# A change to a kernel

A Trainium2 kernel in Tile. Each change is traced through the code before it is run; then its result is given, and at the end why.

## The inputs

From the reference program:

~~~python
kernel_name = 'mk_sandwich_d1_jaxref_r4_adb6c4'
~~~

The reference program's inputs, by name, type and shape:

~~~text
L0_attn_hidden_states: float32 [4, 1024, 256]
L0_attn_attention_mask: float32 [4, 256]
L0_attn_rel_embeddings: float32 [128, 256]
L0_attn_Wq: float32 [256, 256]
L0_attn_bq: float32 [256]
L0_attn_Wk: float32 [256, 256]
L0_attn_bk: float32 [256]
L0_attn_Wv: float32 [256, 256]
L0_attn_bv: float32 [256]
L0_attn_Wo: float32 [256, 256]
L0_attn_bo: float32 [256]
L0_attn_ln_scale: float32 [256]
L0_attn_ln_bias: float32 [256]
L0_ffn_W1: float32 [8, 256, 1024]
L0_ffn_b1: float32 [8, 1024]
L0_ffn_W2: float32 [8, 1024, 256]
L0_ffn_b2: float32 [8, 256]
L0_ffn_Wr: float32 [256, 8]
L0_ffn_br: float32 [8]
~~~

## The kernel

This version passes the check below. Parts that the changes do not touch are left out, as marked.

~~~python
import math
from contextlib import ExitStack
import concourse.bass as bass
import concourse.tile as tile
from concourse import mybir
from concourse._compat import with_exitstack
F32 = mybir.dt.float32
AF = mybir.ActivationFunctionType
ALU = mybir.AluOpType
AX = mybir.AxisListType
PSUM = bass.MemoryType.PSUM
DRAM = bass.MemoryType.DRAM
P = 128
B, S, C = 4, 1024, 256
NH, D = 16, 16
HP = 32
NG = 4
GH = 4
NT = S // P
NTOK = B * S
SPAN = 64
E, FF = 8, 1024
NFC = FF // P
KC = C // P
W = 512
WIN = 3 * P
TW = 255
TC, TP = P, P
HI, LO = 55, 455
QB = 4
# ... lines 31 to 36 left out
SLOTS = E * NTOK + NTOK
I32 = mybir.dt.int32
SCALE = 1.0 / math.sqrt(D * 3)
# ... lines 40 to 47 left out
):
# ... lines 49 to 51 left out
    const = ctx.enter_context(tc.tile_pool(name="const", bufs=1))
    small = ctx.enter_context(tc.tile_pool(name="small", bufs=4))
    ident = const.tile([P, P], F32, name="ident")
# ... lines 55 to 57 left out
    hbm = ctx.enter_context(tc.tile_pool(name="hbm", bufs=1, space=DRAM))
    x1h = hbm.tile([NTOK + P, C], F32, name="x1h")
    x1a = hbm.tile([NTOK - S, C], F32, name="x1a")
    lists = hbm.tile([SLOTS, 1], I32, name="lists")
    b1h = hbm.tile([E, P, NFC], F32, name="b1h")
    dh = hbm.tile([E, C], F32, name="dh")
    rt = ctx.enter_context(tc.tile_pool(name="rt", bufs=1))
    def stats(agg, src):
        st = small.tile([P, 6], F32, name="st")
# ... lines 67 to 74 left out
    def normalize(dst, src, agg, rs, i):
        nc.vector.tensor_scalar(dst, src, agg[:, i, 0:1], rs[:, i : i + 1], ALU.subtract, ALU.mult)
    with ExitStack() as ax:
        wts = ax.enter_context(tc.tile_pool(name="wts", bufs=1))
        wq = wts.tile([P, KC, NG * P], F32, name="wq")
        wk = wts.tile([P, KC, NG * P], F32, name="wk")
        wv = wts.tile([P, KC, C], F32, name="wv")
        wo = wts.tile([P, KC, C], F32, name="wo")
        tab = wts.tile([P, NG, 2, TW + 1], F32, name="tab")
        bias = wts.tile([P, NG, 3], F32, name="bias")
        keep = wts.tile([P, 2], F32, name="keep")
        obb = wts.tile([P, 4, C], F32, name="obb")
        mask = wts.tile([P, 2, P], F32, name="mask")
        m4 = wts.tile([P, QB, P], F32, name="m4")
        p_u = ax.enter_context(tc.tile_pool(name="p_u", bufs=7, space=PSUM))
        p_v = ax.enter_context(tc.tile_pool(name="p_v", bufs=1, space=PSUM))
        xin = ax.enter_context(tc.tile_pool(name="xin", bufs=3))
# ... lines 92 to 104 stand in the diff
            agg = small.tile([P, NT, 2], F32, name="agg")
            for n in range(2):
                stats(agg[:, n, :], xt[:, n, :])
            begun[b, t] = xt, agg, rsqrt(agg, 2, 1e-5)
        def prep1(b, t):
            xt, agg, rs = begun[b, t]
            for n in range(2):
                normalize(xt[:, n, :], xt[:, n, :], agg, rs, n)
            begun[b, t] = xt
        def prep2(b, t):
            xt = begun.pop((b, t))
            if t == 0:
                xT[b] = xts.tile([P, KC, S], F32, name="xT")
            pm = unit()
            for n in range(2):
                for k in range(KC):
# ... lines 121 to 126 stand in the diff
            nc.sync.dma_start(out=xrh[r0 : r0 + 2 * P, :].rearrange("(t p) c -> p t c", p=P), in_=xt)
        wr = rt.tile([P, KC, E], F32, name="wr")
        brb = rt.tile([P, E], F32, name="brb")
        iota = rt.tile([P, E], F32, name="iota")
        ebase = rt.tile([P, E], F32, name="ebase")
        ones_m = rt.tile([P, P], F32, name="ones_m")
        before = rt.tile([P, P], F32, name="before")
        ids = rt.tile([P, B * NT], I32, name="ids")
        count = rt.tile([P, E], F32, name="count")
        rb = rt.tile([P, E * NFC], F32, name="rb")
        drow = rt.tile([E, C], F32, name="drow")
        dsum = rt.tile([P, C], F32, name="dsum")
        four = rt.tile([P, E], F32, name="four")
        num_e = rt.tile([P, E], F32, name="num_e")
# ... lines 141 to 161 stand in the diff
            nc.gpsimd.memset(dsum, 0.0)
            for e in range(E):
                nc.vector.tensor_reduce(four[:, e : e + 1], ident[:, e::HP], AX.X, ALU.add)
            nc.vector.tensor_scalar(num_e, iota, float(E), None, ALU.add)
# ... lines 166 to 257 stand in the diff
                        pm, lhsT=posk[:, g * P : (g + 1) * P], rhs=hot[:, n, :], start=True, stop=True
# ... lines 259 to 329 stand in the diff
            gs, ts = slice(g * P, (g + 1) * P), slice(t, t + 512)
            if (n, what) not in proj:
                for m in ("q",) if what == "q" else ("k", "k_hi"):
                    proj[n, m] = qkp.tile([P, S - 2 * P if m == "k_hi" else S], F32, name=m)
            w = wq if what == "q" else wk
            pm = unit()
            for kc in range(KC):
                nc.tensor.matmul(pm, lhsT=w[:, kc, gs], rhs=xT[b][:, kc, ts], start=(kc == 0), stop=(kc == KC - 1))
            if what == "q":
                nc.scalar.activation(proj[n, "q"][:, ts], pm, AF.Identity, bias=bias[:, g, 0:1], scale=SCALE)
            else:
                tl = min(t + 512, S - 2 * P)
                nc.scalar.activation(
                    proj[n, "k_hi"][:, t:tl], pm[:, : tl - t], AF.Identity, bias=bias[:, g, 1:2], scale=keep[:, 0:1]
                )
                nc.scalar.activation(proj[n, "k"][:, ts], pm, AF.Identity, bias=bias[:, g, 2:3], scale=keep[:, 1:2])
        vals = {}
        def values(b, t):
            if t == 0:
                vals[b] = []
                for g in range(NG):
                    v = vp.tile([P, NT, GH, VW], F32, name="v")
                    nc.gpsimd.memset(v[:, :, :, D:], 0.0)
                    nc.gpsimd.memset(v[:, :, :, D : D + 1], 1.0)
                    vals[b].append(v)
            pm = unit()
            for j in range(2):
                for kc in range(KC):
                    nc.tensor.matmul(
                        pm[:, j * C : (j + 1) * C], lhsT=xT[b][:, kc, (t + j) * P : (t + j + 1) * P],
                        rhs=wv[:, kc, :], start=(kc == 0), stop=(kc == KC - 1),
                    )
            for j in range(2):
                for g in range(NG):
                    nc.vector.tensor_tensor(
                        vals[b][g][:, t + j, :, :D],
                        pm[:, j * C + g * GH * D : j * C + (g + 1) * GH * D].rearrange("p (h e) -> p h e", e=D),
# ... lines 367 to 373 stand in the diff
            us = [unit() for _ in range(GH)]
            for m, src in enumerate(("q", "k")):
                for h in range(GH):
                    r = h * HP
                    nc.tensor.matmul(
# ... lines 379 to 397 stand in the diff
                    w = near[u, m][:, h, (0, 2 * P)[m] : (P, 3 * P)[m]]
                    nc.vector.scalar_tensor_tensor(w, mask[:, m, :], ends[u][:, m, h : h + 1], w, ALU.mult, ALU.add)
        kept, most = {}, {}
        def runs(i):
            x0 = max(i - 1, 0)
            z = min(i + 2, NT)
            xs = [(x0, z, False)]
            if x0 + 4 > NT:
                xs.insert(0, (NT - 4, x0, True))
            else:
                xs.insert(0, (z, x0 + 4, False))
            lo, hi = min(x0, NT - 4), x0 + 4
            ys = []
            if lo > 0:
                ys.append((0, lo, True))
            if hi < NT:
                ys.append((hi, NT, False))
            return xs, ys
        banks = {}
        def turn_x(u):
            n, i = divmod(u, NT)
            a, z = max(i - 1, 0), min(i + 2, NT)
            us = banks["x", u] = [unit() for _ in range(GH)]
            for h in range(GH):
                for c in range(a, z):
                    at = (i - c + 1) * P
                    nc.tensor.matmul(
                        us[h][:, (c - a) * P : (c - a + 1) * P], lhsT=near[u - i + c, 1][:, h, at : at + P], rhs=ident,
                        start=(c == a), stop=False, is_transpose=True,
                    )
        def first_x(u):
# ... lines 429 to 431 left out
            xs, _ = runs(i)
            us = banks.pop(("x", u))
            for c0, c1, small_k in xs:
                for h in range(GH):
                    r = h * HP
                    at = 0 if c0 == a else nw
# ... lines 438 to 445 left out
        def near_x(u, h0, h1):
            n, i = divmod(u, NT)
            a, z = max(i - 1, 0), min(i + 2, NT)
            nw, w0 = (z - a) * P, (a - i + 1) * P
            us, sn, mx = banks["n", u], kept[u], most[u]
            for h in range(h0, h1):
                nc.vector.tensor_tensor_reduce(
                    out=sn[:, h, w0 : w0 + nw], in0=us[h][:, :nw], in1=near[u, 0][:, h, w0 : w0 + nw],
                    scale=1.0, scalar=-3.0e38, op0=ALU.add, op1=ALU.max, accum_out=mx[:, h, 0:1],
                )
                nc.vector.tensor_reduce(mx[:, h, 1:2], us[h][:, nw:], AX.X, ALU.max)
        def first_y(u):
# ... lines 458 to 460 left out
            _, ys = runs(i)
            us = [unit() for _ in range(GH)]
            at = 0
# ... lines 464 to 488 left out
        def turn_near(blk, c):
            n, qb = divmod(blk, NQ)
            t0 = qb * QB
            us = banks["s", blk, c] = [unit() for _ in range(GH)]
            a, z = max(c - 1, t0), min(c + 2, t0 + QB)
            for h in range(GH):
                for t in range(a, z):
                    at = (c - t + 1) * P
                    nc.tensor.matmul(
                        us[h][:, (t - t0) * P : (t - t0 + 1) * P], lhsT=kept[n * NT + t][:, h, at : at + P], rhs=ident,
                        start=(t == a), stop=False, is_transpose=True,
                    )
        def second(blk, c):
# ... lines 502 to 521 left out
            pt = ptp.tile([P, GH, 512], F32, name="pt")
# ... lines 523 to 526 left out
        def attend(blk, c, pt, first, last):
# ... lines 528 to 535 left out
            sv = two.tile([P, 512], F32, name="sv")
            nc.scalar.copy(sv, pv)
            tails.append((blk, sv))
        tails = []
# ... lines 540 to 543 left out
                ctxs[b] = ctp.tile([P, NT, C], F32, name="ctx")
# ... lines 545 to 557 left out
        def others(e):
            w2 = []
            for n in range(2):
                w2.append(ctp.tile([P, NFC // 2, C], F32, name="w2", tag="o", bufs=2))
                nc.sync.dma_start(
                    out=w2[n], in_=w2_d[e, n * FF // 2 : (n + 1) * FF // 2].rearrange("(f p) c -> p f c", p=P)
                )
            lift = small.tile([P, NFC, HP], F32, name="lift", bufs=2)
            nc.vector.memset(lift, 0.0)
            nc.vector.tensor_copy(lift[:, :, :E], rb[:, e * NFC : (e + 1) * NFC].unsqueeze(2).to_broadcast([P, NFC, E]))
            nc.vector.memset(lift[:, :, e : e + 1], 0.0)
            begun[e] = w2, lift
        def others2(e):
            w2, lift = begun.pop(e)
            pm = unit()
            for f in range(NFC):
                r = f % 4 * HP
                nc.tensor.matmul(
                    pm[r : r + HP, :C], lhsT=lift[:, f, :], rhs=w2[f // 4][:, f % 4, :], start=(f < 4), stop=(f >= 4)
                )
            nc.vector.tensor_tensor(dsum, dsum, pm[:, :C], ALU.add)
            if e == E - 1:
                pm = unit()
                nc.tensor.matmul(pm[:E, :C], lhsT=four, rhs=dsum, start=True, stop=True)
                nc.vector.tensor_tensor(drow, drow, pm[:E, :C], ALU.add)
                nc.sync.dma_start(out=dh, in_=drow)
        queue, late, fetched = [], [], {}
        def fetch(b, hf, what, places=None):
            for t in range(0, NT // 2, 2):
                if (b, hf, t, what) not in fetched:
                    w = fetched[b, hf, t, what] = places.pop(0) if places else xin.tile([P, 2, C], F32, name="xt")
# ... lines 589 to 689 left out
            def place():
                pm = unit()
                pk = pm[:, : HT * E]
                nc.tensor.matmul(pk, lhsT=before, rhs=lg.rearrange("p n e -> p (n e)"), start=True, stop=False)
                nc.tensor.matmul(pk, lhsT=ones_m, rhs=acc.rearrange("p n e -> p (n e)"), start=False, stop=True)
                nc.vector.tensor_tensor(
                    acc, pk.rearrange("p (n e) -> p n e", e=E), ebase.unsqueeze(1).to_broadcast([P, HT, E]), ALU.add
                )
                nc.vector.tensor_tensor(acc, acc, lg, ALU.mult)
                sl = small.tile([P, HT], F32, name="sl")
                nc.vector.tensor_reduce(sl, acc, AX.X, ALU.add)
                si = small.tile([P, HT], I32, name="si")
                nc.vector.tensor_copy(si, sl)
                keep_["si"] = si
# ... lines 704 to 763 left out
            base = blk_p.tile([P, E], F32, name="base")
# ... lines 765 to 771 left out
        def slots(part):
            cum, base = sized[part]
            n = NBS[part]
            hot = blk_p.tile([P, n, E + 1], F32, name="hot", bufs=1)
# ... lines 776 to 778 left out
            one = blk_p.tile([P, n, E], F32, name="one", bufs=1)
            nc.vector.tensor_tensor(one, hot[:, :, :E], hot[:, :, 1:], ALU.subtract)
            at = hot[:, :, :E]
# ... lines 782 to 795 left out
        def begin(i):
            part, j = (0, i) if i < NF else (1, i - NF)
            both, res = found[part]
            at = nc.sync.value_load(res[0:1, 0, j : j + 1], min_val=0, max_val=E * NTOK)
# ... lines 800 to 802 left out
        def weights(i):
# ... lines 804 to 810 left out
            if i % 4 == 0:
                tiles = (
                    stg.tile([P, GH, 2, TW + 1], F32, name="stage").rearrange("p h m w -> p (h m w)"),
# ... lines 814 to 816 left out
                tiles = [ptp.tile([P, GH, 512], F32, name="pt").rearrange("p h q -> p (h q)") for _ in range(2)]
# ... lines 818 to 884 left out
        def close(i):
# ... lines 886 to 888 left out
            nc.vector.tensor_tensor(y, y, v["x"], ALU.add)
            nc.gpsimd.indirect_dma_start(
                out=out_r, out_offset=bass.IndirectOffsetOnAxis(ap=v["it"][:, 0:1], axis=0),
                in_=y, in_offset=None, bounds_check=NTOK - 1, oob_is_err=False,
            )
        NU = B * NG * NT
        ORDER = {0: list(range(NT)), 1: [(3 + c) % NT for c in range(NT)]}
        pend = []
        def where(blk, m):
            return blk, ORDER[blk % NQ][m]
        def keys(blk, m):
            c = ORDER[blk % NQ][m]
            pend.append((blk, c, second(blk, c), m == 0, m == NT - 1))
        def sums(keep):
            if len(pend) > keep:
                attend(*pend.pop(0))
        def extras(u):
            n, i = divmod(u, NT)
# ... lines 907 to 920 stand in the diff
                    project(n + 1, "k", 512)
                elif i == 6:
                    project(n + 1, "q", 512)
                if g == NG - 1 and b + 1 < B and 1 <= i < 5:
                    prep2(b + 1, 2 * i - 2)
        def ahead(u, f, lag):
            n, i = divmod(u, NT)
# ... lines 928 to 945 stand in the diff
                f(*args)
        def one_late():
            if late:
                f, *args = late.pop(0)
                f(*args)
        started = []
        def start(i):
            for j in range(len(started), min(i + 1, NB)):
                if j >= NF:
                    if queue or late:
                        break
                    begin(j)
                gather(j)
                started.append(j)
        def fetch_last():
            places = []
            for _ in range(2):
                w = ring.tile([P, GH, WIN], F32, name="qpos", bufs=2).rearrange("p h w -> p (h w)")
# ... lines 964 to 966 left out
        EARLY = {
            (NU - 3, 1): [(weights, 0)],
            (NU - 2, 2): [(start, 2)],
            (NU - 1, 2): [(measure, 0), (measure, 1), (center, 0)],
            (NU, 0): [(weights, 1)],
            (NU, 1): [(turn_in, 0)],
            (NU, 2): [(center, 1), (layer1, 0)],
            (NU + 1, 0): [(fetch_last,)],
            (NU + 1, 1): [(turn_in, 1), (measure, 2), (start, 4)],
            (NU + 1, 2): [(layer2, 0)],
            (NU + 2, 1): [(center, 2)],
            (NU + 2, 2): [(layer1, 1), (close, 0)],
            (NU + 3, 0): [(weights, 2)],
            (NU + 3, 1): [(turn_in, 2), (measure, 3), (start, 5)],
            (NU + 3, 2): [(layer2, 1)],
        }
        def early(u, place):
            for f, *args in EARLY.get((u, place), []):
                f(*args)
        for u in range(NU + QB):
# ... lines 987 to 1004 stand in the diff
                    near_x(u, 2, GH)
# ... lines 1006 to 1047 stand in the diff
                if one:
# ... lines 1049 to 1084 stand in the diff
            sums(0)
        divide(*tails.pop(0))
        weights(3)
        weights(4)
        for i in range(2, NB):
            if i + 1 < NB:
                center(i + 1)
            layer1(i)
            close(i - 1)
            slot()
            if i + 3 < NB:
                while len(started) <= i + 3:
                    slot()
                    if not queue:
                        one_late()
# ... lines 1100 to 1124 left out
def _constants():
# ... lines 1126 to 1132 left out
    gmask = np.zeros((P, NG), np.float32)
# ... lines 1134 to 1143 left out
def kernel(**inputs):
# ... lines 1145 to 1151 left out
    for name, a in given.items():
        arrays[f"in_{name}_dram"] = a
        args.append(nc.dram_tensor(f"in_{name}_dram", a.shape, mybir.dt.from_np(a.dtype), kind="ExternalInput").ap())
# ... lines 1155 to 1159 left out
~~~

## The check

Each version is built for the chip and then run in the instruction-level simulator with its race detector on. The run must end, and the outputs must be finite and agree with the reference within bounds. A version can fail by a data race, a semaphore race, a deadlock, NaN or inf, wrong values, a read of memory that it has not written, or a refusal by the build. The simulator fills memory that was never written with NaN and refuses most reads of bytes that still belong to an earlier tile. Tile gives a tile its slot at its first write; tiles of one tag take their slots in the order in which the code first writes them, while other ready work may be reordered; a deadlock over slots is found when the kernel is built.

## Change 1, to the kernel above

~~~diff
--- before.py
+++ after.py
@@ -92,13 +92,15 @@
         xts = ax.enter_context(tc.tile_pool(name="xts", bufs=1))
         dram = ax.enter_context(tc.tile_pool(name="dram", bufs=1, space=DRAM))
         xrh = dram.tile([NTOK, C], F32, name="xrh")
-        shifts = [[dram.tile([P, GH, W], F32, name=f"shift{n}{m}") for m in range(2)] for n in range(3)]
+        shifts = [dram.tile([P + 1, GH, 2, W], F32, name=f"shift{n}") for n in range(3)]
         def unit():
             return p_u.tile([P, 512], F32, name="u")
         xT = {}
         begun = {}
-        def load(b, t, pool=xin):
-            xt = begun[b, t] = pool.tile([P, 2, C], F32, name="xt")
+        def load(b, t, xt=None):
+            if xt is None:
+                xt = xin.tile([P, 2, C], F32, name="xt")
+            begun[b, t] = xt
             nc.sync.dma_start(out=xt, in_=x_t[b][:, t : t + 2, :])
         def prep(b, t):
             xt = begun[b, t]
@@ -121,6 +123,11 @@
                     at = (k * 2 + n) * P
                     nc.tensor.transpose(pm[:, at : at + P], xt[:, n, k * P : (k + 1) * P], ident)
             nc.scalar.copy(xT[b][:, :, t * P : (t + 2) * P], pm.rearrange("p (k t) -> p k t", k=KC))
+            begun[b, t] = xt
+            if b:
+                prep3(b, t)
+        def prep3(b, t):
+            xt = begun.pop((b, t))
             for n in range(2):
                 nc.gpsimd.tensor_tensor(xt[:, n, :], xt[:, n, :], obb[:, 0, :], ALU.add)
             r0 = (b * NT + t) * P
@@ -141,21 +148,28 @@
         steps = rt.tile([P, B * NT], F32, name="steps")
         behind_t = rt.tile([P, B * NT], F32, name="behind_t")
         ahead_t = rt.tile([P, B * NT], F32, name="ahead_t")
-        def route_setup(sp):
+        ax.enter_context(tc.manual_schedule())
+        ctp = ax.enter_context(tc.tile_pool(name="ctp", bufs=1))
+        two = ax.enter_context(tc.tile_pool(name="two", bufs=3))
+        hot = ctp.tile([P, 2, W], F32, name="hot", tag="o", bufs=2)
+        mix = ctp.tile([P, 2, NG, P], F32, name="mix", tag="o", bufs=2)
+        wT = ctp.tile([P, NG, 2, KC, P], F32, name="wT", tag="ctx")
+        posk = two.tile([P, NG * P], F32, name="posk", tag="sv")
+        relT = rt.tile([P, KC, P], F32, name="relT")
+        bk_row = two.tile([1, NH, HP], F32, name="bk_row", tag="sv")
+        x6 = two.tile([P, 2, C], F32, name="x6", tag="sv")
+        row = rt.tile([P, 5], F32, name="row")
+        far = rt.tile([P, 2, NG, 3], F32, name="far")
+        gmask = rt.tile([P, NG], F32, name="gmask")
+        rows = rt.tile([P, 3], F32, name="rows")
+        def load_routes():
             nc.sync.dma_start(out=wr, in_=wr_d.rearrange("(k p) e -> p k e", p=P))
             nc.sync.dma_start(out=brb, in_=br_d.partition_broadcast(P))
             nc.sync.dma_start(out=iota, in_=iota_d)
+        def route_setup():
             nc.vector.tensor_scalar(ebase, iota, float(E), float(NTOK), ALU.add, ALU.mult)
             nc.gpsimd.affine_select(
                 out=before, in_=ones_m, pattern=[[1, P]], compare_op=ALU.is_gt, fill=0.0, base=0, channel_multiplier=-1
-            )
-            nc.gpsimd.affine_select(
-                out=mask[:, 0, :], in_=ones_m, pattern=[[-1, P]], compare_op=ALU.is_ge, fill=0.0,
-                base=TC - P, channel_multiplier=1,
-            )
-            nc.gpsimd.affine_select(
-                out=mask[:, 1, :], in_=ones_m, pattern=[[1, P]], compare_op=ALU.is_ge, fill=0.0,
-                base=3 * P - 1 - TP - TW, channel_multiplier=-1,
             )
             nc.gpsimd.iota(ids, pattern=[[P, B * NT]], base=0, channel_multiplier=1)
             nc.gpsimd.memset(count, 0.0)
@@ -166,92 +180,83 @@
             nc.gpsimd.iota(steps, pattern=[[1, B * NT]], base=0, channel_multiplier=0, allow_small_or_imprecise_dtypes=True)
             nc.vector.tensor_scalar(behind_t, steps, float(TB), None, ALU.mult)
             nc.vector.tensor_scalar(ahead_t, behind_t, float(TB), None, ALU.add)
-            pad = sp.tile([P, SLOTS // P], I32, name="pad")
+            pad = blk_p.tile([P, SLOTS // P], I32, name="pad", bufs=1)
             nc.gpsimd.memset(pad, NTOK)
             nc.sync.dma_start(out=lists.rearrange("(p n) o -> p (n o)", p=P), in_=pad)
-        def clear(sp):
-            zero = sp.tile([P, GH, W - TW - P], F32, name="zero")
-            nc.gpsimd.memset(zero, 0.0)
-            for pair in shifts:
-                for dt, c0 in zip(pair, (TC, TP)):
-                    nc.sync.dma_start(out=dt[:, :, :c0], in_=zero[:, :, :c0])
-                    nc.sync.dma_start(out=dt[:, :, c0 + TW :], in_=zero[:, :, : W - TW - c0])
-            nc.sync.dma_start(out=x1h[NTOK:, :], in_=zero[:, :2, :P])
+        def others_tiles(sp):
+            return sp[: E * NFC, :P], sp[:E, P : P + C], sp[:, P + C : P + C + E * NFC]
+        def others_load(sp):
+            b1r, b2r, _ = others_tiles(sp)
+            nc.sync.dma_start(out=b1r, in_=b1_d.rearrange("e (f p) -> (e f) p", p=P))
+            nc.sync.dma_start(out=b2r, in_=b2_d)
         def others_setup(sp):
-            b1r = sp.tile([E * NFC, P], F32, name="b1r")
-            nc.sync.dma_start(out=b1r, in_=b1_d.rearrange("e (f p) -> (e f) p", p=P))
-            b2r = sp.tile([E, C], F32, name="b2r")
-            nc.sync.dma_start(out=b2r, in_=b2_d)
+            b1r, b2r, b1c = others_tiles(sp)
             pm = unit()
             nc.tensor.transpose(pm[:, : E * NFC], b1r, ident[: E * NFC, : E * NFC])
-            b1c = sp.tile([P, E * NFC], F32, name="b1c")
             nc.vector.tensor_copy(b1c, pm[:, : E * NFC])
-            nc.sync.dma_start(out=b1h.rearrange("e p f -> p e f"), in_=b1c.rearrange("p (e f) -> p e f", e=E))
             nc.vector.tensor_scalar(rb, b1c, 0.0, None, ALU.max)
             pm = unit()
             nc.tensor.matmul(pm[:E, :C], lhsT=ones_m[:E, :E], rhs=b2r, start=True, stop=True)
             nc.vector.tensor_copy(drow, pm[:E, :C])
+        def others_store(sp):
+            b1c = others_tiles(sp)[2]
+            nc.sync.dma_start(out=b1h.rearrange("e p f -> p e f"), in_=b1c.rearrange("p (e f) -> p e f", e=E))
         with tc.tile_pool(name="setup", bufs=1) as sp:
             relr = sp.tile([P, C], F32, name="relr")
+            raw = sp.tile([P, 2, KC, C], F32, name="raw")
+            brow = sp.tile([1, 2, C], F32, name="brow")
+            zero = sp.tile([P, W - TW], F32, name="zero")
+            bq_row = sp.tile([1, NH, HP], F32, name="bq_row")
+            bcol = rt.tile([P, 2, NG], F32, name="bcol")
             nc.sync.dma_start(out=relr, in_=rel_d)
-            raw = sp.tile([P, 2, KC, C], F32, name="raw")
             nc.sync.dma_start(out=raw[:, 1], in_=wk_d.rearrange("(k p) c -> p k c", p=P))
-            brow = sp.tile([1, 2, C], F32, name="brow")
-            for n, d in enumerate((bq_d, bk_d)):
+            for n, d in ((1, bk_d), (0, bq_d)):
                 nc.sync.dma_start(out=brow[:, n, :], in_=d.rearrange("(o c) -> o c", o=1))
-            hot = sp.tile([P, 2, W], F32, name="hot")
+            load(0, 0)
             nc.sync.dma_start(out=hot[:, 0, :], in_=hotc_d)
             nc.sync.dma_start(out=hot[:, 1, :], in_=hotp_d)
-            gmask = sp.tile([P, NG], F32, name="gmask")
             nc.sync.dma_start(out=gmask, in_=gmask_d)
             nc.sync.dma_start(out=raw[:, 0], in_=wq_d.rearrange("(k p) c -> p k c", p=P))
-            for t in range(0, NT, 2):
-                load(0, t, sp if t == 6 else xin)
-            for n, d in enumerate((bo_d, lns_d, lnb_d, bv_d)):
-                nc.sync.dma_start(out=obb[:, n, :], in_=d.partition_broadcast(P))
+            load(0, 2)
+            def clear(n):
+                nc.sync.dma_start(
+                    out=shifts[n][:P, :, :, : W - TW].rearrange("p h m w -> p (h m) w"),
+                    in_=zero.unsqueeze(1).to_broadcast([P, 2 * GH, W - TW]),
+                )
+                nc.sync.dma_start(out=shifts[n][P : P + 1, 0, 0, :1], in_=zero[:1, :1])
             nc.gpsimd.memset(ones_m, 1.0)
-            for w in (wk, wq):
-                nc.gpsimd.memset(w, 0.0)
-            nc.gpsimd.memset(m4, 0.0)
-            for n, w in ((1, wk), (0, wq)):
-                nc.vector.tensor_copy(
-                    w.rearrange("p k (h e) -> p k h e", e=HP)[:, :, :, :D],
-                    raw[:, n].rearrange("p k (h e) -> p k h e", e=D),
-                )
-            ones = ones_m[0:1, :]
-            bpad = sp.tile([1, 2, NH, HP], F32, name="bpad")
-            nc.vector.memset(bpad, 0.0)
-            for n in range(2):
-                nc.vector.tensor_copy(bpad[:, n, :, :D], brow[:, n, :].rearrange("p (h e) -> p h e", e=D))
-            bflat = bpad.rearrange("o n h e -> o n (h e)")
-            bcol = sp.tile([P, 2, NG], F32, name="bcol")
-            pm = unit()
-            for n in range(2):
-                for g in range(NG):
-                    nc.tensor.matmul(
-                        pm[:, n * NG + g : n * NG + g + 1], lhsT=bflat[:, n, g * P : (g + 1) * P],
-                        rhs=ones[:, 0:1], start=True, stop=True,
-                    )
-            nc.vector.tensor_copy(bcol.rearrange("p n g -> p (n g)"), pm[:, : 2 * NG])
-            row = sp.tile([P, 5], F32, name="row")
+            nc.gpsimd.memset(wk, 0.0)
+            nc.gpsimd.memset(zero, 0.0)
+            nc.gpsimd.memset(wq, 0.0)
+            for w in (bk_row, bq_row):
+                nc.vector.memset(w, 0.0)
             for j in range(5):
                 nc.vector.tensor_reduce(row[:, j : j + 1], ident[:, D + j :: HP], AX.X, ALU.add)
             nc.vector.tensor_scalar(keep[:, 0:1], row[:, 3:4], -1.0, 1.0, ALU.mult, ALU.add)
             nc.vector.tensor_scalar(keep[:, 1:2], row[:, 2:3], -1.0, 1.0, ALU.mult, ALU.add)
-            relT = sp.tile([P, KC, P], F32, name="relT")
-            pm = unit()
-            for k in range(KC):
-                nc.tensor.transpose(pm[:, k * P : (k + 1) * P], relr[:, k * P : (k + 1) * P], ident)
-            nc.vector.tensor_copy(relT.rearrange("p k t -> p (k t)"), pm[:, :C])
-            posk = sp.tile([P, NG * P], F32, name="posk")
-            pm = unit()
-            for k in range(KC):
-                nc.tensor.matmul(pm, lhsT=relT[:, k, :], rhs=wk[:, k, :], start=(k == 0), stop=False)
-            nc.tensor.matmul(pm, lhsT=ones, rhs=bflat[:, 1, :], start=False, stop=True)
-            nc.vector.tensor_copy(posk, pm)
-            far = sp.tile([P, 2, NG, 2], F32, name="far")
-            mix = sp.tile([P, 2, NG, P], F32, name="mix")
-            for g in range(NG):
+            nc.vector.tensor_tensor(rows[:, 0:1], row[:, 2:3], row[:, 3:4], ALU.add)
+            for j in range(2):
+                nc.vector.tensor_tensor(rows[:, 1 + j : 2 + j], row[:, j : j + 1], row[:, 4:5], ALU.add)
+            for n in range(2):
+                nc.vector.tensor_copy(mix[:, n], ident.unsqueeze(1).to_broadcast([P, NG, P]))
+            def widen(n, w):
+                nc.vector.tensor_copy(
+                    w.rearrange("p k (h e) -> p k h e", e=HP)[:, :, :, :D],
+                    raw[:, n].rearrange("p k (h e) -> p k h e", e=D),
+                )
+            def turn_w(g, n, w):
+                pm = unit()
+                for k in range(KC):
+                    nc.tensor.transpose(pm[:, k * P : (k + 1) * P], w[:, k, g * P : (g + 1) * P], ident)
+                nc.scalar.copy(wT[:, g, n].rearrange("p k c -> p (k c)"), pm[:, :C])
+            def key_pos(g0, g1):
+                pm = unit()
+                n = (g1 - g0) * P
+                for k in range(KC):
+                    nc.tensor.matmul(pm[:, :n], lhsT=relT[:, k, :], rhs=wk[:, k, g0 * P : g1 * P], start=(k == 0), stop=False)
+                nc.tensor.matmul(pm[:, :n], lhsT=ones, rhs=bflat[1][:, g0 * P : g1 * P], start=False, stop=True)
+                nc.scalar.copy(posk[:, g0 * P : g1 * P], pm[:, :n])
+            def columns(g):
                 for n, (c0, hi, lo, sc) in enumerate(((TC, HI, LO, 1.0), (TP, LO, HI, SCALE))):
                     pm = unit()
                     nc.tensor.matmul(
@@ -259,71 +264,80 @@
                     )
                     nc.vector.tensor_scalar(far[:, n, g, 0:1], pm[:, hi : hi + 1], sc, None, ALU.mult)
                     nc.vector.tensor_scalar(far[:, n, g, 1:2], pm[:, lo : lo + 1], sc, None, ALU.mult)
-                    nc.vector.tensor_scalar(
-                        tab[:, g, n, :TW], pm[:, c0 : c0 + TW], sc, far[:, n, g, 1:2], ALU.mult, ALU.subtract
-                    )
-                    nc.vector.tensor_tensor(tab[:, g, n, TW:], far[:, n, g, 0:1], far[:, n, g, 1:2], ALU.subtract)
-                    nc.vector.tensor_copy(mix[:, n, g, :], ident)
                     for j in range(2):
                         nc.vector.tensor_scalar(
                             mix[:, n, g, D + 2 * n + j :: HP], gmask, far[:, n, g, j : j + 1], None, ALU.mult
                         )
-            for t in range(0, NT, 2):
-                prep(0, t)
-                prep1(0, t)
-                prep2(0, t)
-            turned = {}
-            for n, w in enumerate((wq, wk)):
-                for g in range(NG):
-                    pm = unit()
+                    nc.vector.tensor_scalar(far[:, n, g, 2:3], pm[:, lo : lo + 1], -sc, None, ALU.mult)
+                    nc.scalar.activation(tab[:, g, n, :TW], pm[:, c0 : c0 + TW], AF.Identity, bias=far[:, n, g, 2:3], scale=sc)
+                    nc.vector.tensor_tensor(tab[:, g, n, TW:], far[:, n, g, 0:1], far[:, n, g, 1:2], ALU.subtract)
+            def bias_rows():
+                pm = unit()
+                for n in range(2):
+                    for g in range(NG):
+                        nc.tensor.matmul(
+                            pm[:, n * NG + g : n * NG + g + 1], lhsT=bflat[n][:, g * P : (g + 1) * P],
+                            rhs=ones[:, 0:1], start=True, stop=True,
+                        )
+                nc.vector.tensor_copy(bcol.rearrange("p n g -> p (n g)"), pm[:, : 2 * NG])
+            def fold(g):
+                pm = unit()
+                for n in range(2):
                     for k in range(KC):
-                        nc.tensor.transpose(pm[:, k * P : (k + 1) * P], w[:, k, g * P : (g + 1) * P], ident)
-                    wT = turned[n, g] = sp.tile([P, KC, P], F32, name="wT", bufs=2 * NG)
-                    nc.scalar.copy(wT.rearrange("p k c -> p (k c)"), pm[:, :C])
-            for n, w in enumerate((wq, wk)):
-                for g in range(NG):
-                    pm = unit()
-                    for k in range(KC):
-                        nc.tensor.matmul(
-                            pm[:, k * P : (k + 1) * P], lhsT=turned[n, g][:, k, :], rhs=mix[:, n, g, :], start=True, stop=True
-                        )
+                        at = (n * KC + k) * P
+                        nc.tensor.matmul(pm[:, at : at + P], lhsT=wT[:, g, n, k, :], rhs=mix[:, n, g, :], start=True, stop=True)
+                for n, w in enumerate((wq, wk)):
                     at = D + 2 * n
                     nc.vector.tensor_copy(
                         w[:, :, g * P : (g + 1) * P].rearrange("p k (h e) -> p k h e", e=HP)[:, :, :, at : at + 2],
-                        pm[:, :C].rearrange("p (k h e) -> p k h e", k=KC, e=HP)[:, :, :, at : at + 2],
+                        pm[:, n * C : (n + 1) * C].rearrange("p (k h e) -> p k h e", k=KC, e=HP)[:, :, :, at : at + 2],
                     )
-            pm = unit()
-            for n in range(2):
-                for g in range(NG):
-                    nc.tensor.matmul(
-                        pm[:, n * NG + g : n * NG + g + 1], lhsT=mix[:, n, g, :], rhs=bcol[:, n, g : g + 1],
-                        start=True, stop=True,
-                    )
-            for g in range(NG):
-                nc.vector.tensor_scalar(bias[:, g, 0:1], pm[:, g : g + 1], SCALE, row[:, 2:3], ALU.mult, ALU.add)
-                nc.vector.tensor_tensor(bias[:, g, 0:1], bias[:, g, 0:1], row[:, 3:4], ALU.add)
+                pm = unit()
+                for n in range(2):
+                    nc.tensor.matmul(pm[:, n : n + 1], lhsT=mix[:, n, g, :], rhs=bcol[:, n, g : g + 1], start=True, stop=True)
+                nc.vector.tensor_scalar(bias[:, g, 0:1], pm[:, 0:1], SCALE, rows[:, 0:1], ALU.mult, ALU.add)
                 for j in range(2):
                     nc.vector.tensor_scalar(
-                        bias[:, g, 1 + j : 2 + j], pm[:, NG + g : NG + g + 1], keep[:, j : j + 1], row[:, j : j + 1],
-                        ALU.mult, ALU.add,
+                        bias[:, g, 1 + j : 2 + j], pm[:, 1:2], keep[:, j : j + 1], rows[:, 1 + j : 2 + j], ALU.mult, ALU.add
                     )
-                    nc.vector.tensor_tensor(bias[:, g, 1 + j : 2 + j], bias[:, g, 1 + j : 2 + j], row[:, 4:5], ALU.add)
-            nc.sync.dma_start(out=wv, in_=wv_d.rearrange("(k p) c -> p k c", p=P))
-            route_setup(sp)
-            nc.sync.dma_start(out=wo, in_=wo_d.rearrange("(k p) c -> p k c", p=P))
-            others_setup(sp)
-            clear(sp)
-        ax.enter_context(tc.manual_schedule())
-        ctp = ax.enter_context(tc.tile_pool(name="ctp", bufs=1))
-        two = ax.enter_context(tc.tile_pool(name="two", bufs=3))
+            ones = ones_m[0:1, :]
+            bflat = [w.rearrange("o h e -> o (h e)") for w in (bq_row, bk_row)]
+            pm = unit()
+            for k in range(KC):
+                nc.tensor.transpose(pm[:, k * P : (k + 1) * P], relr[:, k * P : (k + 1) * P], ident)
+            nc.scalar.copy(relT.rearrange("p k t -> p (k t)"), pm[:, :C])
+            widen(1, wk)
+            for n, w in ((1, bk_row), (0, bq_row)):
+                nc.vector.tensor_copy(w[:, :, :D], brow[:, n, :].rearrange("p (h e) -> p h e", e=D))
+            turn_w(0, 1, wk)
+            key_pos(0, 1)
+            prep(0, 0)
+            bias_rows()
+            columns(0)
+            prep1(0, 0)
+            widen(0, wq)
+            prep(0, 2)
+            turn_w(0, 0, wq)
+            prep2(0, 0)
+            prep1(0, 2)
+            prep2(0, 2)
+            fold(0)
+            for n in range(3):
+                clear(n)
+                if n == 0:
+                    load(0, 4)
+                    load(0, 6, x6)
+                    nc.sync.dma_start(out=wv, in_=wv_d.rearrange("(k p) c -> p k c", p=P))
+                    for n_, d in ((3, bv_d), (0, bo_d)):
+                        nc.sync.dma_start(out=obb[:, n_, :], in_=d.partition_broadcast(P))
+            nc.sync.dma_start(out=x1h[NTOK:, :], in_=zero[:, :C])
         stg = ax.enter_context(tc.tile_pool(name="stg", bufs=1))
+        ptp = ax.enter_context(tc.tile_pool(name="ptp", bufs=2))
         blk_p = ax.enter_context(tc.tile_pool(name="blk", bufs=4))
         qkp = ax.enter_context(tc.tile_pool(name="qkp", bufs=2))
         vp = ax.enter_context(tc.tile_pool(name="vp", bufs=NG + 1))
         ring = ax.enter_context(tc.tile_pool(name="ring", bufs=4))
-        ptp = ax.enter_context(tc.tile_pool(name="ptp", bufs=2))
         pv = p_v.tile([P, 512], F32, name="pv")
-        nc.vector.memset(pv, 0.0)
         proj = {}
         def project(n, what, t):
             b, g = divmod(n, NG)
@@ -367,7 +381,7 @@
                         obb[:, 3, g * GH * D : (g + 1) * GH * D].rearrange("p (h e) -> p h e", e=D), ALU.add,
                     )
         near, ends = {}, {}
-        def tables(u):
+        def tables(u, place=None):
             n, i = divmod(u, NT)
             g = n % NG
             ts = slice(i * P, (i + 1) * P)
@@ -379,19 +393,26 @@
                         us[h][:, m * (TW + 1) : (m + 1) * (TW + 1)], lhsT=proj[n, src][r : r + HP, ts],
                         rhs=tab[r : r + HP, g, m, :], start=True, stop=True,
                     )
-            st = stg.tile([P, GH, 2, TW + 1], F32, name="stage")
+            if place is None:
+                place = stg.tile([P, GH, 2, TW + 1], F32, name="stage").rearrange("p h m w -> p (h m w)")
+            st = place.rearrange("p (h m w) -> p h m w", h=GH, m=2)
             for h in range(GH):
                 nc.scalar.copy(st[:, h].rearrange("p m w -> p (m w)"), us[h][:, : 2 * (TW + 1)])
-            en = small.tile([P, 2, GH], F32, name="ends")
+            en = small.tile([P, 2, GH], F32, name="ends", bufs=6)
             nc.gpsimd.tensor_copy(en, st[:, :, :, TW].rearrange("p h m -> p m h"))
             ends[u] = en
-            for m, c0 in ((1, TP), (0, TC)):
-                nc.sync.dma_start(out=shifts[u % 3][m][:, :, c0 : c0 + TW], in_=st[:, :, m, :TW])
+            for m0, m1 in ((1, 2), (0, 1)) if u < QB else ((0, 2),):
+                nc.sync.dma_start(out=shifts[u % 3][:P, :, m0:m1, W - TW :], in_=st[:, :, m0:m1, :TW])
         def skewed(u, m):
-            dt = shifts[u % 3][m]
+            dt = shifts[u % 3]
+            i = u % NT
+            c0, c1 = (P if i == 0 else 0), (2 * P if i == NT - 1 else WIN)
             near[u, m] = nr = ring.tile([P, GH, WIN], F32, name=("qpos", "kpos")[m], bufs=(2, 4)[m])
-            skew = bass.AP(tensor=dt.tensor, offset=dt.offset + P - 1, ap=[[GH * W - 1, P], [W, GH], [1, WIN]])
-            nc.sync.dma_start(out=nr, in_=skew)
+            skew = bass.AP(
+                tensor=dt.tensor, offset=dt.offset + m * W + W - TW - 1 + c0,
+                ap=[[2 * GH * W - 1, P], [2 * W, GH], [1, c1 - c0]],
+            )
+            nc.sync.dma_start(out=nr[:, :, c0:c1], in_=skew)
         def mend(u, m):
             if u % NT != (0, NT - 1)[m]:
                 for h in range(GH):
@@ -907,14 +928,15 @@
             b, g = divmod(n, NG)
             if u >= NU:
                 return
-            if u % 3 == 1 and u // 3 < E:
-                others(u // 3)
-            if u % 3 == 0 and 1 <= u // 3 <= E:
-                others2(u // 3 - 1)
+            setup_rest(u)
+            if u % 3 == 0 and 2 <= u // 3 < E + 2:
+                others(u // 3 - 2)
+            if u % 3 == 2 and 2 <= u // 3 < E + 2:
+                others2(u // 3 - 2)
             if g == 0 and i < 4 and b:
                 values(b, 2 * i)
             if n + 1 < NU // NT:
-                if i == 4:
+                if i == 3:
                     project(n + 1, "q", 0)
                     project(n + 1, "k", 0)
                 elif i == 5:
@@ -928,18 +950,70 @@
             b, g = divmod(n, NG)
             if u < NU and g == NG - 1 and b + 1 < B and 0 <= i - lag < 4:
                 f(b + 1, 2 * (i - lag))
-        for what in ("q", "k"):
-            for t in (0, 512):
-                project(0, what, t)
-        for u in range(3):
-            tables(u)
-            skewed(u, 1)
+        def mask_setup():
+            nc.gpsimd.affine_select(
+                out=mask[:, 0, :], in_=ones_m, pattern=[[-1, P]], compare_op=ALU.is_ge, fill=0.0,
+                base=TC - P, channel_multiplier=1,
+            )
+            nc.gpsimd.affine_select(
+                out=mask[:, 1, :], in_=ones_m, pattern=[[1, P]], compare_op=ALU.is_ge, fill=0.0,
+                base=3 * P - 1 - TP - TW, channel_multiplier=-1,
+            )
+            nc.gpsimd.memset(m4, 0.0)
+            nc.vector.memset(pv, 0.0)
+        def place():
+            return ptp.tile([P, GH, 512], F32, name="pt").rearrange("p h w -> p (h w)")
+        prep(0, 4)
+        prep(0, 6)
+        project(0, "q", 0)
+        project(0, "k", 0)
+        prep1(0, 4)
+        prep1(0, 6)
+        tables(0)
+        mask_setup()
+        prep2(0, 4)
+        prep2(0, 6)
+        tables(1, place())
+        skewed(0, 1)
+        project(0, "k", 512)
+        tables(2, place())
+        skewed(1, 1)
+        skewed(0, 0)
+        aside = place().rearrange("p (n h q) -> n p h q", n=4, h=GH)
+        project(0, "q", 512)
+        values(0, 0)
+        values(0, 2)
+        skewed(2, 1)
+        tables(3)
+        skewed(1, 0)
+        for t in range(0, NT, 2):
+            prep3(0, t)
+        key_pos(1, NG)
+        mend(0, 1)
+        mend(1, 1)
+        mend(0, 0)
+        misc = []
+        def setup_rest(u):
+            g = u + 1
+            if g < NG:
+                for n, w in ((1, wk), (0, wq)):
+                    turn_w(g, n, w)
+                columns(g)
             if u < 2:
-                skewed(u, 0)
-            values(0, 2 * u)
-        values(0, 6)
-        for u, m in ((0, 1), (1, 1), (0, 0)):
-            mend(u, m)
+                values(0, 4 + 2 * u)
+            elif u == 3:
+                load_routes()
+            elif u == 4:
+                misc.append(ctp.tile([P, 4, C], F32, name="misc", tag="o", bufs=2).rearrange("p n c -> p (n c)"))
+                others_load(misc[0])
+                nc.sync.dma_start(out=wo, in_=wo_d.rearrange("(k p) c -> p k c", p=P))
+                for j, d in ((1, lns_d), (2, lnb_d)):
+                    nc.sync.dma_start(out=obb[:, j, :], in_=d.partition_broadcast(P))
+            elif u == 5:
+                others_setup(misc[0])
+                others_store(misc[0])
+            elif u == 7:
+                route_setup()
         def slot():
             if queue and not (late and queue[0][0] is begin):
                 f, *args = queue.pop(0)
@@ -987,18 +1061,34 @@
             blk, s = u // QB - 1, u % QB
             one = u < NU
             two_ = blk >= 0
-            if s == 0:
-                early(u, 0)
-                slot()
-                ahead(u, load, 0)
+            if u < QB:
+                turn_x(u)
+                first_x(u)
+                near_x(u, 0, GH)
+                if u + 4 < NU:
+                    tables(u + 4)
+                if u + 3 < NU:
+                    skewed(u + 3, 1)
+                if u + 2 < NU:
+                    skewed(u + 2, 0)
+                if u:
+                    fold(u)
+                if u + 2 < NU:
+                    mend(u + 2, 1)
+                first_y(u)
+                if u + 1 < NU:
+                    mend(u + 1, 0)
+                extras(u)
+            elif s == 0:
                 if one:
                     turn_x(u)
                 if one:
                     first_x(u)
+                if one:
+                    near_x(u, 0, 2)
                 if two_:
                     pm = maxima(blk)
-                if one:
-                    near_x(u, 0, 2)
+                one_late()
                 if two_:
                     add_maxima(blk, pm)
                 if one:
@@ -1006,42 +1096,45 @@
                 sums(0)
                 if two_:
                     turn_near(*where(blk, 2 * s))
-                if tails:
-                    divide(*tails.pop(0))
-                if two_:
-                    keys(blk, 2 * s)
-                if u + 2 < NU:
-                    mend(u + 2, 1)
-                ahead(u, prep, 0)
-                slot()
-                if u + 3 < NU:
-                    tables(u + 3)
-                    skewed(u + 3, 1)
-                if 0 < u + 2 < NU:
-                    skewed(u + 2, 0)
-                sums(0)
-                slot()
-                early(u, 1)
-                if two_:
-                    turn_near(*where(blk, 2 * s + 1))
-                if two_:
-                    keys(blk, 2 * s + 1)
                 if not one:
                     slot()
                     slot()
+                if two_:
+                    keys(blk, 2 * s)
+                if tails:
+                    divide(*tails.pop(0))
+                slot()
+                ahead(u, prep1, 1)
+                ahead(u, load, 0)
+                extras(u)
+                if u + 2 < NU:
+                    mend(u + 2, 1)
+                slot()
+                if u + 4 < NU:
+                    tables(u + 4)
+                if u + 3 < NU:
+                    skewed(u + 3, 1)
+                if u + 2 < NU:
+                    skewed(u + 2, 0)
+                slot()
+                early(u, 1)
                 if u + 1 < NU:
                     mend(u + 1, 0)
-                ahead(u, prep1, 1)
+                early(u, 0)
+                if two_:
+                    turn_near(*where(blk, 2 * s + 1))
+                ahead(u, prep, 0)
+                if two_:
+                    keys(blk, 2 * s + 1)
+                sums(0)
                 if one:
                     first_y(u)
-                one_late()
                 early(u, 2)
-                extras(u)
             else:
-                early(u, 0)
-                ahead(u, load, 0)
                 if two_:
                     turn_near(*where(blk, 2 * s))
+                if tails:
+                    divide(*tails.pop(0))
                 if two_:
                     keys(blk, 2 * s)
                 slot()
@@ -1049,36 +1142,37 @@
                     turn_x(u)
                 if one:
                     first_x(u)
-                if one:
-                    near_x(u, 0, GH)
-                slot()
-                if u + 2 < NU:
-                    mend(u + 2, 1)
-                sums(0)
-                if u + 3 < NU:
-                    tables(u + 3)
-                    skewed(u + 3, 1)
-                if 0 < u + 2 < NU:
-                    skewed(u + 2, 0)
-                if u + 1 < NU:
-                    mend(u + 1, 0)
-                if tails:
-                    divide(*tails.pop(0))
-                sums(0)
+                ahead(u, load, 0)
                 early(u, 1)
-                if two_:
-                    turn_near(*where(blk, 2 * s + 1))
-                ahead(u, prep1, 1)
-                if two_:
-                    keys(blk, 2 * s + 1)
-                if one:
-                    first_y(u)
-                slot()
                 if not one:
                     slot()
                     slot()
+                if one:
+                    near_x(u, 0, GH)
+                ahead(u, prep1, 1)
+                slot()
+                sums(0)
+                if u + 4 < NU:
+                    tables(u + 4)
+                if u + 3 < NU:
+                    skewed(u + 3, 1)
+                if u + 2 < NU:
+                    skewed(u + 2, 0)
+                one_late()
+                sums(0)
+                if two_:
+                    turn_near(*where(blk, 2 * s + 1))
+                early(u, 0)
+                if two_:
+                    keys(blk, 2 * s + 1)
+                if u + 2 < NU:
+                    mend(u + 2, 1)
+                if one:
+                    first_y(u)
                 ahead(u, prep, 0)
-                one_late()
+                slot()
+                if u + 1 < NU:
+                    mend(u + 1, 0)
                 early(u, 2)
                 extras(u)
         while pend:
~~~

### Trace

1. Hunks in order.
 - `shifts`: six tiles `[P, GH, W]` become three `[P + 1, GH, 2, W]`. `load` takes a destination.
 - `prep2` splits off `prep3` (the `xrh` store).
 - Setup: moved after `manual_schedule`. `hot`, `mix` and `misc` use ctp tag "o", `wT` tag "ctx", `posk`, `bk_row` and `x6` tag "sv". Work is cut into `turn_w`, `key_pos`, `columns`, `fold`.
 - `pv` memset moves to `mask_setup`.
 - `tables`/`skewed`: new place, `ends` bufs 6, new skew offset, clipped edges.
 - `extras`: calls `setup_rest`, shifts `others` and `project`.
 - Prologue rewritten. Main loop gains a `u < QB` branch, looks ahead by 4, and reorders slots and `early`.

2. Skew arithmetic. Offset is `m*512 + 256 + c0`, row step `4096 - 1`. Partition p, window column c reads storage column 256 - p + c; data starts at 257, so the data index is c - p - 1. The old form read 127 - p + c with data at 128: also c - p - 1. Does it leave initialised bytes? For p = 0, c = 383 it reaches column 639, which is column 127 of the next (h, m) block, inside the zeroed `: W - TW` (257). For p = 127, m = 1, h = 3, c = 383 it reaches row 128 element 0, written by `shifts[n][P : P + 1, 0, 0, :1]`. Closed.

3. Clipped windows. i = 0 leaves `nr[:, :, 0:128]` unwritten and i = 7 leaves `256:384`. Who reads them? `turn_x` reads key tile c = 0 only for i = 0, 1, at 128 or 256; key tile 7 for i = 6, 7, at 0 or 128. `near_x` at i = 0 starts at w0 = 128, and at i = 7 covers 0..256. `mend` m = 0 skips i = 0 and m = 1 skips i = 7. Closed by `if u % NT != (0, NT - 1)[m]`.

4. Reuse of three shift tiles with lookahead 4. `tables(u + 4)` overwrites the storage of u + 1. Trip 0: `tables(4)` writes `shifts[1]`; `skewed(1, 1)` and `skewed(1, 0)` stand in the prologue. `tables(3)` follows both skews of 0. Trip u in the middle: `skewed(u + 1, 0)` was issued on trip u - 1. Every read precedes its overwrite in code.

5. Ring slots. qpos has 2: `skewed(u + 2, 0)` needs qpos u free, and `near_x(u)` precedes it in all three branches. kpos has 4: after `turn_x(u)` live tiles are u, u+1, u+2, and u+3 fits. `ends` holds about five live tiles, under 6. The stage has 1 slot, but `tables(1)` and `tables(2)` use the two pt slots; their DMAs come before any `second`. `aside` is never accessed in the printed lines, so by first-write allocation it takes nothing.

6. Projection timing. `tables(u + 4)` at i = 4 needs tile 0 of group n + 1; `project` runs at i = 3. For a new batch, `xT` columns 0..511 need `prep2` t = 0 and 2, issued at i = 1, 2. The upper half at i = 5 and 6 needs t = 4, 6, issued at i = 3, 4. `prep1` for a tile precedes `extras` on its trip, in the s == 0 branch too. Group 0 has 512-upper projections in the prologue before trip 0's `tables(4)`.

7. Setup dependencies. Does `key_pos(1, NG)` see folded weights? Only `fold(0)` has run, touching columns 0..127, while it reads 128..511. On trip u = 0..2 `setup_rest` runs `turn_w(u+1)` and `columns(u+1)`, and trip u + 1 runs `fold(u+1)`. `project(1)` at u = 3 follows `fold(1)`. `tab[:, g]` for g = 1 is written at u = 0 and read at u = 4. `bflat[0]` lives in the setup pool, and `bias_rows` runs inside that pool; `bcol` is in rt. `ones` and `bflat` are assigned before the first helper call. Algebra: `tab` = pm·sc − lo·sc, and `bias` adds `rows`, the sums formerly added singly.

8. Shared tags. "o": `hot` last read by `columns(3)` at u = 2, `mix` by `fold(3)` at u = 3; `misc` is written at u = 4, `w2` at u = 6 after `others_store` at u = 5. All are 4 KiB. "ctx": `wT` ends at u = 3, while the first divide follows block 0, at u = 8. "sv": three setup tiles in three slots, all finished before the first `sv`. `misc` regions: `[:64, 0:128]`, `[:8, 128:384]`, `[:, 384:448]`, each written before its read.

9. Moved initial values. `dsum` is cleared in `route_setup` at u = 7; the first `others2` is at u = 8. `rb` comes at u = 5, `others(0)` at u = 6. The last `others2` is at u = 29, below 32 where the first finished half can start its tail. `obb` rows 1, 2 and `wo` are loaded at u = 4, before that tail. `pv` is cleared before any `attend`.

10. PSUM units, 7. At s == 0, after `near_x(u, 0, 2)`, two units plus pm stay live across `one_late`, leaving four. At u = NU two `slot()` calls stand between `turn_near` and `keys` with four units held, leaving three. The queued functions are mostly left out; `place` holds one. No printed function in the queue needs four at once, but this does not fully close. The units written by `columns` are read by VectorE and ScalarE; Tile serialises same-bank pairs, which the Trainium skill's PSUM page requires of any two engines.

11. pt slots. s == 0 does `sums(0)`, two `keys`, `sums(0)`: two live. Other trips: the leftover from `keys(2s + 1)` and the next `keys(2s)` make two, then `sums(0)`. Two bufs suffice, and tails hold one entry for the divide.

12. Early work. Slots per trip stay at 3, plus 2 past NU. At NU + 1, `start(4)` now follows one slot of that trip instead of two, and `fetch_last` follows it. Whether `begin(3)` and `begin(4)` must already have been popped depends on NF and on left-out queue pushes. Undecided, a residual risk.

13. Space: rt grows by `relT` (1 KiB) and small tiles, blk by `pad` (1152 bytes); the total cannot be formed. Setup itself shrinks.

14. Weighing: no printed line yields a fault. The riskiest new access is the spilled skew read at the last row, closed by the write of row P. Remaining risk is slot timing near the tail and PSUM units under queued work. The forecast is a pass.

Verdict before the run: it passes the check (chance of passing: 69 in 100).

### Result

The version passed the check.

## Why change 1 passed

A near version read memory that it had not written, or went out of bounds:

~~~text
RuntimeError: Attempt to read data for sbuf tensor xT_4166 (id: 350) accessed memory that's potentially conflicting with
  - xT_253 (line 119, id: 63)
~~~

From that version to this one:

~~~diff
--- before.py
+++ after.py
@@ -416,13 +416,4 @@
         def mend(u, m):
             if u % NT != (0, NT - 1)[m]:
-                if u <= QB and 0:
-                    w = near[u, m][:, :, (0, 2 * P)[m] : (P, 3 * P)[m]]
-                    t = aside[u % 2 * 2 + m]
-                    nc.gpsimd.tensor_tensor(
-                        t, mask[:, m, :].unsqueeze(1).to_broadcast([P, GH, P]),
-                        ends[u][:, m, :].unsqueeze(2).to_broadcast([P, GH, P]), ALU.mult,
-                    )
-                    nc.vector.tensor_tensor(w, w, t, ALU.add)
-                    return
                 for h in range(GH):
                     w = near[u, m][:, h, (0, 2 * P)[m] : (P, 3 * P)[m]]
@@ -949,7 +940,7 @@
                     project(n + 1, "q", 0)
                     project(n + 1, "k", 0)
-                elif i == 4:
+                elif i == 5:
                     project(n + 1, "k", 512)
-                elif i == 5:
+                elif i == 6:
                     project(n + 1, "q", 512)
                 if g == NG - 1 and b + 1 < B and 1 <= i < 5:
~~~

`xT` has one slot (`bufs=1`), and `prep2(b + 1, 2 * i - 2)` fills the next batch's tile at i = 1..4 of the last group. Each call writes 256 columns. `project` reads 512 columns from t, so the lower half is complete after i = 2 and may be projected at `i == 3`, the line this change moved. The upper half needs t = 4 and t = 6, issued at i = 3 and i = 4. In `extras` the projections stand before `prep2`, so i = 5 is the first trip on which `project(n + 1, "k", 512)` finds columns 768 to 1023 written. The line `elif i == 5:` keeps this right.

The near version had that call at `elif i == 4:`, ahead of the t = 6 `prep2` of the same trip. Those bytes were still the earlier batch's. The message fits: a read of `xT_4166` conflicts with `xT_253`. It does not name the reading instruction; likely it is that key matmul at the first batch change (u = 28). The rule comes from the checker and its message: most reads of bytes that still belong to an earlier tile are refused. The removed `and 0` block was dead code.

On a chip. No chip run of this version is shown, and a pass in the simulator leaves that open.

The trace in hindsight. The forecast was right. Step 6 decided it: upper-half transposes at i = 3 and 4, projections at i = 5 and 6. It did not state that `extras` projects before `prep2` within a trip, which is what makes i = 4 too early.

Step 5 is false in "about five live tiles": at `tables(u + 4)` the tiles still to be read or just written are u + 1 to u + 4, four, so six slots still suffice.

Step 14 named the spilled skew read as riskiest; the near run shows the `xT` order was another tight place. Steps 10 and 12 left doubts resting on left-out queue functions and NF. The pass settles both for the checker, as it does the space total step 13 could not form. Step 9's time for the first tail is a guess. Step 12 is false in "Slots per trip stay at 3" for the first four trips: the new `u < QB` branch calls no `slot()` and no `one_late()`. The count holds from u = 4 on, and the pass shows that the missing calls did no harm.

To carry over. When a change moves reads of a single-slot tile that is refilled in pieces, list the trip of each piece's write and of each read, and where both fall on one trip compare their order in the code.
